# A change to a kernel

A Trainium2 kernel in Tile for eight cores. Each change is traced through the code before it is run; then its result is given, and at the end why.

## The inputs

From the reference program:

~~~python
kernel_name = 'mk_flamingo_gated_d2_seqx_r8_7bd7d8'
~~~

The reference program's inputs, by name, type and shape, before any split over the cores:

~~~text
x: bfloat16 [4, 256, 256]
ctx_2048: bfloat16 [4, 256, 256]
g_xattn: bfloat16 [2]
g_ffn: bfloat16 [2]
L0_ffn_gate_w: bfloat16 [256, 8]
L0_ffn_w1: bfloat16 [8, 256, 128]
L0_ffn_b1: bfloat16 [8, 128]
L0_ffn_w2: bfloat16 [8, 128, 256]
L0_ffn_b2: bfloat16 [8, 256]
L0_ffn_shared_w1: bfloat16 [256, 256]
L0_ffn_shared_b1: bfloat16 [256]
L0_ffn_shared_w2: bfloat16 [256, 256]
L0_ffn_shared_b2: bfloat16 [256]
L1_ffn_rw1: bfloat16 [256, 128]
L1_ffn_rw2: bfloat16 [128, 8]
L1_ffn_w1: bfloat16 [8, 256, 1024]
L1_ffn_b1: bfloat16 [8, 1024]
L1_ffn_w2: bfloat16 [8, 1024, 256]
L1_ffn_b2: bfloat16 [8, 256]
~~~

## The kernel

This version passes the check below.

~~~python
import numpy as np
import concourse.bass as bass
import concourse.tile as tile
from concourse import mybir
F32 = mybir.dt.float32
BF = mybir.dt.bfloat16
I32 = mybir.dt.int32
U32 = mybir.dt.uint32
ALU = mybir.AluOpType
ACT = mybir.ActivationFunctionType
AX = mybir.AxisListType
P = 128
EN = mybir.EngineType
GROUPS = [list(range(8))]
NEG = -10000.0
def input_shard_spec():
    b = ("core_a", "core_b")
    return {"x": (b, "hbm", None), "ctx_2048": (b, None, None)}
def _tables():
    ident = np.eye(P, dtype=np.float32)
    i = np.arange(P)
    tri = np.where(i[None, :] <= i[:, None], 0.0, NEG).astype(np.float32)
    ind = np.zeros((10, 11 * P), np.float32)
    for r in range(10):
        ind[r, r * P:(r + 1) * P] = 1.0
    for e in range(8):
        ind[e, 10 * P + 32 * (e % 4) + 2 + e // 4] = 1.0
    small = np.zeros((P, 16), np.float32)
    small[:, 0:8] = np.arange(8)
    m = i % 32
    small[:, 8] = np.where(m < 16, 0.25, 0.0)
    small[:, 9] = np.where(m >= 16, 0.25, 0.0)
    small[:, 10] = np.where((m == 16) | (m == 17), 0.0, 0.25)
    small[:, 11] = np.where((m == 0) | (m == 1), 0.0, 0.25)
    small[:, 12] = m == 16
    small[:, 13] = m == 0
    small[:, 14] = m == 17
    small[:, 15] = m == 1
    far = np.array([[NEG if r % 2 == 0 else 0.0] for r in range(8)], np.float32)
    return ident, np.concatenate([tri, tri.T], axis=1), ind, small, far
def kernel(tc: tile.TileContext, ins: dict, outs: list) -> None:
    import ml_dtypes
    nc = tc.nc
    V, S, G, T, SP = nc.vector, nc.scalar, nc.gpsimd, nc.tensor, nc.sync
    out = outs[0]
    bf = ml_dtypes.bfloat16
    ident_t, tri_t, ind_t, small_t, far_t = _tables()
    d_ident = nc.inline_tensor(ident_t, name="d_ident")
    d_tri = nc.inline_tensor(tri_t.astype(bf), name="d_tri")
    d_ind = nc.inline_tensor(ind_t.astype(bf), name="d_ind")
    d_small = nc.inline_tensor(small_t, name="d_small")
    d_far = nc.inline_tensor(far_t, name="d_far")
    with tc.sbuf_pool(name="cst", bufs=1) as C, \
            tc.sbuf_pool(name="wrk", bufs=3) as W, \
            tc.psum_pool(name="ps", bufs=4) as PS, \
            tc.psum_pool(name="po", bufs=2) as PO, \
            tc.psum_pool(name="pt", bufs=2) as PT, \
            tc.manual_schedule(engines={EN.PE, EN.DVE, EN.Activation, EN.Pool, EN.SP}):
        cnt = [0]
        def ct(shape, dt, name=None):
            cnt[0] += 1
            return C.tile(shape, dt, name=name or f"c{cnt[0]}")
        x0 = ct([P, 256], BF, "x0")
        SP.dma_start(out=x0[:], in_=ins["x"][0])
        ctx = ct([P, 2, 256], BF, "ctx")
        S.dma_start(out=ctx[:], in_=ins["ctx_2048"][0].rearrange("(t p) d -> p t d", p=P))
        identf = ct([P, P], F32, "identf")
        SP.dma_start(out=identf[:], in_=d_ident[:, :])
        gg = ct([P, 4], BF, "gg")
        S.dma_start(out=gg[:, 0:2], in_=ins["g_xattn"][:].unsqueeze(0).broadcast_to([P, 2]))
        S.dma_start(out=gg[:, 2:4], in_=ins["g_ffn"][:].unsqueeze(0).broadcast_to([P, 2]))
        S.preload_act_table(ACT.Gelu)
        w1 = ct([P, 8, 2, P], BF, "w1")
        SP.dma_start(out=w1[:], in_=ins["L0_ffn_w1"].rearrange("e (p t) h -> p e t h", t=2))
        sw1 = ct([P, 2, 256], BF, "sw1")
        SP.dma_start(out=sw1[:], in_=ins["L0_ffn_shared_w1"].rearrange("(p t) h -> p t h", t=2))
        small = ct([P, 16], F32, "small")
        SP.dma_start(out=small[:], in_=d_small[:, :])
        iota8 = small[:, 0:8]
        gw = ct([P, 2, 8], BF, "gw")
        SP.dma_start(out=gw[:], in_=ins["L0_ffn_gate_w"].rearrange("(p t) e -> p t e", t=2))
        w2 = ct([P, 8, 256], BF, "w2")
        SP.dma_start(out=w2[:], in_=ins["L0_ffn_w2"].rearrange("e p d -> p e d"))
        ind = ct([10, 11 * P], BF, "ind")
        SP.dma_start(out=ind[:], in_=d_ind[:, :])
        b1r = ct([10, P], BF, "b1r")
        SP.dma_start(out=b1r[0:8, :], in_=ins["L0_ffn_b1"][:, :])
        SP.dma_start(out=b1r[8:10, :], in_=ins["L0_ffn_shared_b1"].rearrange("(t p) -> t p", p=P))
        fb1 = ct([8, 8, P], BF, "fb1")
        SP.dma_start(out=fb1[:], in_=ins["L1_ffn_b1"].rearrange("e (t p) -> t e p", p=P))
        pid = SP.partition_id()
        ctx2 = ct([P, 2, 256], BF, "ctx2")
        SP.dma_start(out=ctx2[:, 0, :], in_=ins["ctx_2048"][0][bass.ds((pid % 2) * P, P), :])
        SP.dma_start(out=ctx2[:, 1, :], in_=ins["ctx_2048"][0][bass.ds((1 - pid % 2) * P, P), :])
        far = ct([P, 1], F32, "far")
        SP.dma_start(out=far[:], in_=d_far[bass.ds(pid, 1), :].broadcast_to([P, 1]))
        fw1, fw2 = [], []
        def load_fw2(e):
            a = ct([P, 8, 256], BF, f"fw2_{e}")
            SP.dma_start(out=a[:], in_=ins["L1_ffn_w2"][e].rearrange("(t p) d -> p t d", p=P))
            fw2.append(a)
        sw2 = ct([P, 2, 256], BF, "sw2")
        SP.dma_start(out=sw2[:], in_=ins["L0_ffn_shared_w2"].rearrange("(t p) d -> p t d", p=P))
        load_fw2(0)
        tri = ct([P, 2, P], BF, "tri")
        SP.dma_start(out=tri[:].rearrange("p a b -> p (a b)"), in_=d_tri[:, :])
        b2r = ct([9, 256], BF, "b2r")
        SP.dma_start(out=b2r[0:8, :], in_=ins["L0_ffn_b2"][:, :])
        SP.dma_start(out=b2r[8:9, :], in_=ins["L0_ffn_shared_b2"][:].unsqueeze(0))
        load_fw2(1)
        fb2 = ct([8, 256], BF, "fb2")
        SP.dma_start(out=fb2[:], in_=ins["L1_ffn_b2"][:, :])
        load_fw2(2)
        rw1 = ct([P, 2, P], BF, "rw1")
        SP.dma_start(out=rw1[:], in_=ins["L1_ffn_rw1"].rearrange("(p t) h -> p t h", t=2))
        rw2 = ct([P, 8], BF, "rw2")
        SP.dma_start(out=rw2[:], in_=ins["L1_ffn_rw2"][:, :])
        for e in range(3, 8):
            load_fw2(e)
        for e in range(8):
            a = ct([P, 2, 1024], BF, f"fw1_{e}")
            SP.dma_start(out=a[:], in_=ins["L1_ffn_w1"][e].rearrange("(p t) h -> p t h", t=2))
            fw1.append(a)
        cut = (slice(0, P), slice(P, 2 * P))
        def stats(n, tag):
            st = ct([P, 6 * n + 3], F32, f"st{tag}")
            G.memset(st[:, 6 * n:6 * n + 2], 0.0)
            G.memset(st[:, 6 * n + 2:], 256 * 1e-5)
            return st
        def aggr(st, tag):
            mv = W.tile([P, 2], F32, name=f"mv{tag}")
            V.bn_aggr(mv[:], st)
            rs = W.tile([P, 1], F32, name=f"rs{tag}")
            G.tensor_tensor(rs[:], mv[:, 1:2], neghalf[:], ALU.pow)
            return mv, rs
        def norm_transposed(xin, mv, rs, tag, order):
            xn = ct([P, 256], F32, f"xn{tag}")
            V.tensor_scalar(xn[:], xin, mv[:, 0:1], rs[:], ALU.subtract, ALU.mult)
            xT = [ct([P, P], BF, f"xT{tag}{t}") for t in range(2)]
            xTf = [ct([P, P], (BF, F32)[order], f"xTf{tag}{t}") for t in range(2)]
            pts = [PT.tile([P, P], F32, name=f"ptn{tag}{t}", tag="pt") for t in range(2)]
            for t in range(2):
                T.transpose(pts[t][:], xn[:, t::2], identf[:])
            for dst in ((xT,), (xTf, xT))[order]:
                S.copy(dst[0][:], pts[0][:])
                V.tensor_copy(dst[1][:], pts[1][:])
            for t in range(2 - 2 * order):
                V.tensor_tensor(xTf[t][:], pts[t][:], xT[t][:], ALU.subtract)
            return xT, xTf
        BIG = 2.0 ** 20 + 1.0
        LOW = 1.5 * 2.0 ** 14
        def round_fp8(v, o, n, tag):
            d = ct([P, n], F32, f"rd{tag}")
            q = ct([P, n], F32, f"rq{tag}")
            return q[:], (lambda: V.scalar_tensor_tensor(d[:], v, BIG, v, ALU.mult, ALU.subtract),
                    lambda: V.scalar_tensor_tensor(q[:], v, BIG, d[:], ALU.mult, ALU.subtract),
                    lambda: V.tensor_scalar(o, q[:], LOW, LOW, ALU.add, ALU.subtract))
        def indices(lg, s8, tag):
            ix = W.tile([P, 8], U32, name=f"ix{tag}")
            V.max_index(ix[:], s8, lg)
            return ix
        idle = ct([P, 512], BF, "idle")
        def keep_warm(n, pool=PT, tag="pt"):
            pw = pool.tile([P, 512], F32, name="pw", tag=tag)
            for _ in range(n):
                T.matmul(pw[:], lhsT=idle[:, 0:P], rhs=idle[:], start=True, stop=True)
        ones = ct([P, P], BF, "ones")
        gate = ct([P, 10], F32, "gate")
        identb = ct([P, P], BF, "identb")
        ident = identb[:]
        neghalf = ct([P, 1], F32, "neghalf")
        G.memset(neghalf[:], -0.5)
        st0 = stats(1, "0")
        G.memset(idle[:], 0.0)
        G.memset(ones[:], 1.0)
        G.memset(gate[:, 8:10], 2.0)
        G.tensor_copy(identb[:], identf[:])
        low = ct([P, 1], F32, "low")
        G.memset(low[:], LOW)
        lown = ct([P, 1], F32, "lown")
        G.memset(lown[:], -LOW)
        V.bn_stats(st0[:, 0:6], x0[:])
        mv0, rs0 = aggr(st0[:], "0")
        cen = ct([P, 256], F32, "cen")
        V.tensor_scalar(cen[:], x0[:], mv0[:, 0:1], None, ALU.subtract)
        rsl = ct([P, 1], F32, "rsl")
        G.tensor_scalar(rsl[:], rs0[:], 448.0 / 1e-4, None, ALU.mult)
        cam = ct([P, 4], BF, "cam")
        V.tensor_reduce(cam[:], ctx[:].rearrange("p t (b k) -> p (t b) k", k=P), AX.X, ALU.max, apply_absolute_value=True)
        keep_warm(7, PS, "ps")
        pa = PT.tile([4, P], BF, name="pa", tag="pt")
        T.transpose(pa[:], cam[:], ident)
        keep_warm(1, PS, "ps")
        xam = ct([P, 2], F32, "xam")
        V.tensor_reduce(xam[:], cen[:].rearrange("p (b k) -> p b k", k=P), AX.X, ALU.max, apply_absolute_value=True)
        xr = ct([P, 2], F32, "xr")
        V.reciprocal(xr[:], xam[:])
        cm = ct([4, 1], BF, "cm")
        V.tensor_reduce(cm[:], pa[:], AX.X, ALU.max)
        pb = PO.tile([P, 4], F32, name="pb", tag="po")
        T.matmul(pb[:], lhsT=cm[:].broadcast_to([4, P]), rhs=identb[0:4, 0:4], start=True, stop=True)
        keep_warm(9)
        xsc = ct([P, 2], F32, "xsc")
        V.tensor_scalar(xsc[:], xr[:], 448.0, rsl[:], ALU.mult, ALU.min)
        xv = ct([P, 256], F32, "xv")
        V.tensor_scalar(xv[:, cut[0]], cen[:, cut[0]], xsc[:, 0:1], None, ALU.mult)
        S.activation(xv[:, cut[1]], cen[:, cut[1]], ACT.Copy, scale=xsc[:, 1:2])
        csf = ct([P, 4], F32, "csf")
        V.tensor_scalar(csf[:], pb[:], 1e-6, 1.0 / 448.0, ALU.max, ALU.mult)
        crc = ct([P, 4], F32, "crc")
        V.reciprocal(crc[:], csf[:])
        cmx = ct([1, 1], F32, "cmx")
        wide = ct([1, 1], I32, "wide")
        cv = ct([P, 4, P], F32, "cv")
        cq = ct([P, 4, P], BF, "cq")
        xs = ct([P, 2], F32, "xs")
        G.tensor_scalar(xs[:], xam[:], rs0[:], 1e-4, ALU.mult, ALU.max)
        xs4 = ct([P, 2], F32, "xs4")
        G.tensor_scalar(xs4[:], xs[:], 1.0 / 448.0, None, ALU.mult)
        xw = ct([P, 256], F32, "xw")
        S.activation(xw[:], xv[:], ACT.Copy, scale=BIG)
        xd = ct([P, 256], F32, "xd")
        G.tensor_tensor(xd[:], xw[:], xv[:], ALU.subtract)
        xe = ct([P, 256], F32, "xe")
        G.tensor_tensor(xe[:], xw[:], xd[:], ALU.subtract)
        for i in range(2):
            V.tensor_scalar(cv[:, i, :], ctx[:, 0, cut[i]], crc[:, i:i + 1], None, ALU.mult)
            S.activation(cv[:, 2 + i, :], ctx[:, 1, cut[i]], ACT.Copy, scale=crc[:, 2 + i:3 + i])
        tg = ct([P, 4], F32, "tg")
        S.activation(tg[:], gg[:], ACT.Tanh)
        csg = ct([P, 4], F32, "csg")
        S.activation(csg[:], csf[:], ACT.Copy, scale=tg[:, 0:1])
        sc4 = ct([P, 2, 2], F32, "sc4")
        (rc0q, rc0), (_, rc1) = [round_fp8(cv[:, 2 * n:2 * n + 2, :].rearrange("p a k -> p (a k)"),
                        cq[:, 2 * n:2 * n + 2, :].rearrange("p a k -> p (a k)"), 256, f"c{n}") for n in range(2)]
        rc = [rc0, rc1]
        cq0 = ct([P, 2, P], F32, "cq0")
        for k, n in ((0, 0), (1, 0), (0, 1), (1, 1)):
            rc[n][k]()
        S.activation(cq0[:].rearrange("p a k -> p (a k)"), rc0q, ACT.Identity, bias=low[:])
        for k in range(2):
            S.activation(sc4[:, :, k], csg[:, k::2], ACT.Copy, scale=xs4[:, k:k + 1])
        xq = ct([P, 256], BF, "xq")
        V.tensor_scalar(xq[:], xe[:], LOW, LOW, ALU.add, ALU.subtract)
        rc[1][2]()
        px = []
        def pair_transposed(src, idn, copy, dt, tag):
            p = PS.tile([P, 2, P], dt, name="pq", tag="ps")
            for b in range(2):
                T.transpose(p[:, b, :], src[b], idn)
            a = ct([P, 2, P], BF, f"qT{tag}")
            copy(a[:], p[:])
            return a
        cqT0 = pair_transposed([cq0[:, b, :] for b in range(2)], identf[:],
                               lambda o, p: S.activation(o, p, ACT.Identity, bias=lown[:]), F32, "c0")
        xqT = pair_transposed([xq[:, cut[b]] for b in range(2)], ident, V.tensor_copy, BF, "x")
        cqT1 = pair_transposed([cq[:, 2 + b, :] for b in range(2)], ident, V.tensor_copy, BF, "c1")
        cqT = [cqT0, cqT1]
        for n in range(2):
            p = PO.tile([P, 2, P], F32, name="px", tag="po")
            for b in range(2):
                T.matmul(p[:, b, :], lhsT=xqT[:, b, :], rhs=cqT[n][:, b, :], start=True, stop=True)
            px.append(p)
        bK = ct([P, 2], F32, "bK")
        pk = PS.tile([P, 2, 2, P], BF, name="pk", tag="ps")
        for j in range(2):
            for a in range(2):
                T.transpose(pk[:, j, a, :], ctx2[:, a, cut[j]], ident)
        kk1 = ct([P, 2, 2, 2, P], BF, "kk1")
        keep_warm(3)
        phs = []
        for blk, n in ((0, 4), (1, 4), (2, 2)):
            ph = PS.tile([P, 4, P], F32, name=f"ph{blk}", tag="ps")
            T.matmul(ph[:, 0:n, :], lhsT=b1r[:], rhs=ind[:, blk * 512:blk * 512 + n * P], start=True, stop=False)
            phs.append(ph)
        keep_warm(2, PO, "po")
        x1a = ct([P, 256], F32, "x1a")
        x1 = ct([P, 256], F32, "x1")
        st1 = stats(2, "1")
        def product(n, b):
            prev, o = ((x0, x1a), (x1a, x1))[b]
            V.scalar_tensor_tensor(o[:, cut[n]], px[n][:, b, :], sc4[:, n, b:b + 1], prev[:, cut[n]], ALU.mult, ALU.add)
        product(0, 0)
        product(1, 0)
        product(0, 1)
        product(1, 1)
        V.bn_stats(st1[:, 0:6], x1[:, cut[0]])
        V.bn_stats(st1[:, 6:12], x1[:, cut[1]])
        V.scalar_tensor_tensor(bK[:], small[:, 14:16], far[:], small[:, 12:14], ALU.mult, ALU.add)
        for a in range(2):
            for r in range(2):
                S.activation(kk1[:, :, r, a, :], pk[:, :, a, :], ACT.Identity, scale=small[:, 10 + r:11 + r],
                             bias=(small[:, 12 + r:13 + r], bK[:, r:r + 1])[a])
        st2 = stats(1, "2")
        st3 = stats(4, "3")
        gwf = ct([P, 2, 8], F32, "gwf")
        G.tensor_copy(gwf[:], gw[:])
        vaug = ct([P, 2, 16, 17], BF, "vaug")
        G.memset(vaug[:, :, :, 16:17], 1.0)
        xeo = ct([P, 576], BF, "xeo")
        G.memset(xeo[:], 0.0)
        mv1, rs1 = aggr(st1[:], "1")
        V.tensor_reduce(cmx[:], csf[0:1, :], AX.X, ALU.max)
        V.tensor_scalar(wide[:], cmx[:], 3.75 / 448.0, None, ALU.is_gt)
        G.memset(xeo[:, 17:529].rearrange("p (n c) -> p n c", c=32)[:, :, 0], 1.0)
        gbz = ct([P, 8, 8, 32], BF, "gbz")
        G.memset(gbz[:], 0.0)
        G.tensor_copy(vaug[:, :, :, 0:16], ctx2[:].rearrange("p t (h d) -> p t h d", d=16))
        xT1, xTf1 = norm_transposed(x1[:], mv1, rs1, "1", 1)
        def hidden0(blk, n):
            for i in range(n):
                e = blk * 4 + i
                for t in range(2):
                    wt = w1[:, e, t, :] if e < 8 else sw1[:, t, (e - 8) * P:(e - 7) * P]
                    T.matmul(phs[blk][:, i, :], lhsT=wt, rhs=xT1[t][:], start=False, stop=(i == n - 1 and t == 1))
        hb = ct([P, 10, P], BF, "hb")
        plg = PO.tile([P, 8], F32, name="plg", tag="po")
        for t in range(2):
            T.matmul(plg[:], lhsT=xTf1[t][:], rhs=gwf[:, t, :], start=(t == 0), stop=(t == 1))
        hidden0(0, 4)
        hidden0(1, 4)
        hidden0(2, 2)
        pgb = PT.tile([P, 8, 8], BF, name="pgb", tag="pt")
        for e in range(8):
            T.transpose(pgb[:, e, :], fb1[:, e, :], ident[0:8, 0:8])
        s8 = ct([P, 8], F32, "s8")
        V.max(s8[:], plg[:])
        ixf = indices(plg[:], s8[:], "0")
        df = ct([P, 1], F32, "df")
        V.tensor_tensor(df[:], s8[:, 0:1], s8[:, 1:2], ALU.subtract)
        th = ct([P, 1], F32, "th")
        S.activation(th[:], df[:], ACT.Tanh, scale=0.5)
        S.activation(hb[:, 0:4, :], phs[0][:], ACT.Gelu)
        S.activation(hb[:, 4:8, :], phs[1][:], ACT.Gelu)
        S.activation(hb[:, 8:10, :], phs[2][:, 0:2, :], ACT.Gelu)
        gB = ct([P, 8], F32, "gB")
        gD = ct([P, 8], F32, "gD")
        V.tensor_scalar(gB[:], iota8, ixf[:, 1:2], None, ALU.is_equal)
        V.scalar_tensor_tensor(gD[:], iota8, ixf[:, 0:1], gB[:], ALU.is_equal, ALU.subtract)
        V.scalar_tensor_tensor(gate[:, 0:8], gD[:], th[:], gD[:], ALU.add, ALU.mult)
        pgt = PT.tile([10, P], F32, name="pgt", tag="pt")
        T.transpose(pgt[:], gate[:], identf[:])
        keep_warm(2, PS, "ps")
        gateT = ct([10, P], BF, "gateT")
        V.tensor_scalar(gateT[:], pgt[:], 0.5, None, ALU.mult)
        b1T = ct([P, 8, 8], F32, "b1T")
        V.tensor_copy(b1T[:], pgb[:])
        for g in range(2):
            S.activation(gbz[:, 4 * g:4 * g + 4, :, g], pgb[:, 4 * g:4 * g + 4, :], ACT.Gelu)
        S.preload_act_table(ACT.Exp)
        hg = ct([P, 8, P], BF, "hg")
        for e0, e1 in ((0, 4), (4, 6), (6, 8)):
            pg = PS.tile([P, e1 - e0, P], F32, name=f"pg{e0}", tag="ps")
            for e in range(e0, e1):
                T.matmul(pg[:, e - e0, :], lhsT=ind[:, e * P:(e + 1) * P], rhs=gateT[:], start=True, stop=True)
            V.tensor_tensor(hg[:, e0:e1, :], hb[:, e0:e1, :], pg[:], ALU.mult)
        py = PO.tile([P, 256], F32, name="py0", tag="po")
        T.matmul(py[:], lhsT=gateT[0:9, :], rhs=b2r[:], start=True, stop=False)
        for t in range(2):
            T.matmul(py[:], lhsT=hb[:, 8 + t, :], rhs=sw2[:, t, :], start=False, stop=False)
        for e in range(8):
            T.matmul(py[:], lhsT=hg[:, e, :], rhs=w2[:, e, :], start=False, stop=(e == 7))
        x2 = ct([P, 256], F32, "x2")
        V.scalar_tensor_tensor(x2[:], py[:], tg[:, 2:3], x1[:], ALU.mult, ALU.add)
        wide_reg = nc.values_load(wide[:], engines=(EN.PE, EN.DVE, EN.Activation, EN.Pool, EN.SP), min_val=0, max_val=1)
        V.bn_stats(st2[:, 0:6], x2[:])
        mv2, rs2 = aggr(st2[:], "2")
        def queries(j, engines, qe):
            for r, copy in enumerate(engines):
                pe = PT.tile([P, P], BF, name="pe", tag="pt")
                T.transpose(pe[:], xeo[:, 272 * r + j * P:272 * r + (j + 1) * P], ident)
                copy(qe[:, r, :], pe[:])
        def row_maxima():
            nmx = ct([P, 16], F32, "nmx")
            for j in range(2):
                queries(j, (S.copy, V.tensor_copy), qe1)
                for g in range(4):
                    rows = slice(32 * g, 32 * g + 32)
                    ps = PT.tile([P, 2, 2, P], F32, name="psm", tag="pt")
                    T.matmul(ps[:, :, 0, :], lhsT=ident, rhs=tri[:, 0:1, :].broadcast_to([P, 2, P]), start=True, stop=False)
                    for r in range(2):
                        T.matmul(ps[:, r, 0, :], lhsT=qe1[rows, r, :], rhs=kk1[rows, j, r, 0, :], start=False, stop=(r == 1))
                    for r in range(2):
                        T.matmul(ps[:, r, 1, :], lhsT=qe1[rows, r, :], rhs=kk1[rows, j, r, 1, :], start=True, stop=True)
                    h = 8 * j + 2 * g
                    V.tensor_reduce(nmx[:, h:h + 2], ps[:].rearrange("p r a k -> p r (a k)"), AX.X, ALU.max, negate=True)
            cols = xeo[:, 16:528].rearrange("p (r g c) -> p g r c", r=2, c=32)[:, :, :, 0]
            V.tensor_copy(cols, nmx[:].rearrange("p (g r) -> p g r", r=2))
        sps = {}
        def mask_scores(j, g):
            sps[j, g] = PS.tile([P, 2, 2, P], F32, name="pst", tag="ps")
            T.matmul(sps[j, g][:, :, 0, :], lhsT=ident, rhs=tri[:, 1:2, :].broadcast_to([P, 2, P]), start=True, stop=False)
        def scores_t(j, gs, qe):
            for a in range(2):
                for r in range(2):
                    for g in gs:
                        rows = slice(32 * g, 32 * g + 32)
                        T.matmul(sps[j, g][:, r, a, :], lhsT=kk1[rows, j, r, a, :], rhs=qe[rows, r, :],
                                 start=(a == 1), stop=(a == 1 or r == 1))
        pTs = {}
        def weights(j, g):
            pTs[j, g] = ct([P, 2, 2, P], BF, f"pT{j}{g}")
            S.activation(pTs[j, g][:], sps[j, g][:], ACT.Exp)
        pov = {}
        def values(j, g):
            k = 2 * j + g // 2
            if g % 2 == 0:
                pov[k] = PO.tile([P, 4, 17], F32, name="pov", tag="po")
            for r in range(2):
                h = 8 * j + 2 * g + r
                for a in range(2):
                    T.matmul(pov[k][:, h % 4, :], lhsT=pTs[j, g][:, r, a, :], rhs=vaug[:, a, h, :], start=(a == 0), stop=(a == 1))
        x3 = ct([P, 256], F32, "x3")
        rden = ct([P, 16], F32, "rden")
        ov = ct([P, 16, 16], F32, "ov")
        def attended(k):
            hs = slice(4 * k, 4 * k + 4)
            c = slice(64 * k, 64 * k + 64)
            return (lambda: V.reciprocal(rden[:, hs], pov[k][:, :, 16]),
                    lambda: V.scalar_tensor_tensor(ov[:, hs, :], pov[k][:, :, 0:16], tg[:, 1:2],
                                                   rden[:, hs].unsqueeze(2).broadcast_to([P, 4, 16]), ALU.mult, ALU.mult),
                    lambda: V.tensor_tensor(x3[:, c], x2[:, c], ov[:, hs, :].rearrange("p h d -> p (h d)"), ALU.add),
                    lambda: V.bn_stats(st3[:, 6 * k:6 * k + 6], x3[:, c]))
        cvec = ct([P, 2, 256], BF, "cvec")
        pcv = {}
        def constants(g, quarter):
            if quarter == 0:
                pcv[g] = PT.tile([P, 256], F32, name="pcv", tag="pt")
            for t in range(2 * quarter, 2 * quarter + 2):
                for j in range(4):
                    T.matmul(pcv[g][32 * j:32 * j + 32, :], lhsT=gbz[:, 4 * g + j, t, :], rhs=fw2[4 * g + j][:, t, :],
                             start=(t == 0), stop=(t == 7 and g == 1))
            if quarter == 3 and g == 0:
                T.matmul(pcv[0][:], lhsT=ind[0:8, 10 * P:], rhs=fb2[:], start=False, stop=True)
        for quarter in range(4):
            constants(0, quarter)
        S.copy(cvec[:, 0, :], pcv[0][:])
        keep_warm(1)
        V.tensor_scalar(xeo[:].rearrange("p (r c) -> p r c", r=2)[:, :, 0:256].rearrange("p r (g c) -> p r g c", c=32)[:, :, :, 0:16],
                        x2[:].rearrange("p (g r d) -> p r g d", r=2, d=16), mv2[:, 0:1], rs2[:], ALU.subtract, ALU.mult)
        for g in range(4):
            mask_scores(0, g)
        qe0, qe1 = [ct([P, 2, P], BF, f"qe{j}") for j in range(2)]
        queries(0, (S.copy, V.tensor_copy), qe0)
        keep_warm(1, PO, "po")
        with tc.If(wide_reg != 0):
            row_maxima()
            queries(0, (S.copy, V.tensor_copy), qe0)
        scores_t(0, range(4), qe0)
        queries(1, (V.tensor_copy, V.tensor_copy), qe1)
        keep_warm(2)
        for g in range(4):
            weights(0, g)
        for k, gs in enumerate(((0, 1), (2, 3))):
            for g in gs:
                mask_scores(1, g)
            scores_t(1, gs, qe1)
            for g in gs:
                weights(1, g)
            for g in gs:
                values(0, g)
            if k == 0:
                for step in attended(0):
                    step()
        for g in (0, 1):
            values(1, g)
        for steps in zip(attended(1), attended(2)):
            for step in steps:
                step()
        constants(1, 0)
        constants(1, 1)
        for g in (2, 3):
            values(1, g)
        constants(1, 2)
        constants(1, 3)
        for step in attended(3):
            step()
        S.preload_act_table(ACT.Gelu)
        mv3, rs3 = aggr(st3[:], "3")
        V.tensor_tensor(cvec[:, 1, :], pcv[1][:], cvec[:, 0, :], ALU.add)
        keep_warm(7, PS, "ps")
        xT3, xTl3 = norm_transposed(x3[:], mv3, rs3, "3", 0)
        he = {}
        phe = {}
        def hidden_matmuls(e, half):
            if half == 0:
                he[e] = ct([P, 8, P], BF, f"he{e}")
            phe[e, half] = PS.tile([P, 4, P], F32, name="phe", tag="ps")
            for i in range(4):
                ht = half * 4 + i
                for t in range(2):
                    T.matmul(phe[e, half][:, i, :], lhsT=fw1[e][:, t, ht * P:(ht + 1) * P], rhs=xT3[t][:], start=(t == 0), stop=(t == 1))
        def hidden_gelu(e, half, on_act):
            ph = phe[e, half]
            if on_act:
                for i in range(4):
                    ht = half * 4 + i
                    S.activation(he[e][:, ht, :], ph[:, i, :], ACT.Gelu, bias=b1T[:, e, ht:ht + 1])
            else:
                hp = W.tile([P, 4, P], F32, name="hp")
                V.tensor_tensor(hp[:], ph[:], b1T[:, e, half * 4:half * 4 + 4].unsqueeze(2).broadcast_to([P, 4, P]), ALU.add)
                S.activation(he[e][:, half * 4:half * 4 + 4, :], hp[:], ACT.Gelu)
        def hidden_half(e, half, on_act):
            hidden_matmuls(e, half)
            hidden_gelu(e, half, on_act)
        def hidden(e, acts):
            for half in range(2):
                hidden_half(e, half, half in acts)
        accs = [x3]
        cw = ct([P, 4, 32], BF, "cw")
        G.memset(cw[:], 0.0)
        x4 = ct([P, 256], BF, "x4")
        pys = {}
        def project(e):
            pys[e] = PT.tile([P, 256], F32, name="pye", tag="pt")
            for ht in range(8):
                T.matmul(pys[e][:], lhsT=he[e][:, ht, :], rhs=fw2[e][:, ht, :], start=(ht == 0), stop=(ht == 7))
        def accumulate(e):
            o = W.tile([P, 256], F32, name="na1")
            V.scalar_tensor_tensor(o[:], pys[e][:], gr[:, e:e + 1], accs[-1][:], ALU.mult, ALU.add)
            accs.append(o)
        hidden_matmuls(0, 0)
        prh = PO.tile([P, P], F32, name="prh", tag="po")
        for n, (xt, t) in enumerate(((xT3, 0), (xTl3, 0), (xT3, 1), (xTl3, 1))):
            T.matmul(prh[:], lhsT=rw1[:, t, :], rhs=xt[t][:], start=(n == 0), stop=(n == 3))
        rhs = [ct([P, P], (F32, BF, BF)[i], f"rh{i}") for i in range(3)]
        for i in range(2):
            S.activation(rhs[i][:], prh[:], ACT.Gelu)
        G.tensor_tensor(rhs[2][:], rhs[0][:], rhs[1][:], ALU.subtract)
        hidden_gelu(0, 0, False)
        hidden_half(0, 1, False)
        hidden_half(1, 0, False)
        plr = PO.tile([P, 8], F32, name="plr", tag="po")
        for i in (1, 2):
            T.matmul(plr[:], lhsT=rhs[i][:], rhs=rw2[:], start=(i == 1), stop=(i == 2))
        r8 = ct([P, 8], F32, "r8")
        V.max(r8[:], plr[:])
        nh = ct([P, 1], F32, "nh")
        V.tensor_scalar(nh[:], r8[:, 0:1], -0.5, None, ALU.mult)
        tt = ct([P, 8], F32, "tt")
        S.activation(tt[:], r8[:], ACT.Tanh, bias=nh[:], scale=0.5)
        ixr = indices(plr[:], r8[:], "1")
        hidden_half(1, 1, True)
        project(0)
        de = ct([P, 8], F32, "de")
        V.tensor_scalar(de[:], tt[:], -1.0, 1.0, ALU.mult, ALU.add)
        oh = ct([P, 2, 8], BF, "oh")
        for k in range(2):
            V.tensor_scalar(oh[:, k, :], iota8, ixr[:, k:k + 1], None, ALU.is_equal)
        V.reciprocal(de[:], de[:])
        ex = ct([P, 8], F32, "ex")
        esum = ct([P, 1], F32, "esum")
        V.scalar_tensor_tensor(ex[:], tt[:], 1.0, de[:], ALU.add, ALU.mult, accum_out=esum[:])
        hidden_half(2, 0, False)
        rsum = ct([P, 1], F32, "rsum")
        V.reciprocal(rsum[:], esum[:])
        ww = ct([P, 2], F32, "ww")
        V.tensor_scalar(ww[:], ex[:, 0:2], rsum[:], tg[:, 3:4], ALU.mult, ALU.mult)
        rA = ct([P, 8], F32, "rA")
        V.tensor_scalar(rA[:], oh[:, 0, :], ww[:, 0:1], None, ALU.mult)
        gr = ct([P, 8], F32, "gr")
        V.scalar_tensor_tensor(gr[:], oh[:, 1, :], ww[:, 1:2], rA[:], ALU.mult, ALU.add)
        hidden_half(2, 1, True)
        pct = PO.tile([P, 16], F32, name="pct", tag="po")
        T.matmul(pct[:], lhsT=ones[:], rhs=oh[:].rearrange("p k e -> p (k e)"), start=True, stop=True)
        flg = ct([P, 16], BF, "flg")
        V.tensor_copy(flg[:], pct[:])
        flga = ct([P, 8, 16], BF, "flga")
        with tc.collective(replica_groups=GROUPS, shared_outs=[flga[:]], sems=1) as cc:
            (recv,) = cc.sems
            inc = cc.remote_dma_broadcast_einops(flga[:], flg[:], remote_sem=recv, repeat="R p f -> S p R f")
            cc.wait_inc(recv, inc, acquire=[flga[:]])
        project(1)
        accumulate(0)
        hidden(3, ())
        accumulate(1)
        project(2)
        hidden(4, ())
        accumulate(2)
        project(3)
        def weigh_constants():
            m = flga
            for n in (4, 2, 1):
                o = W.tile([P, n, 16], F32, name=f"fm{n}")
                G.tensor_tensor(o[:], m[:, 0:n, :], m[:, n:2 * n, :], ALU.add)
                m = o
            act = W.tile([P, 2, 8], F32, name="act")
            G.tensor_scalar(act[:].rearrange("p k e -> p (k e)"), m[:, 0, :], 1.0, None, ALU.min)
            for k in range(2):
                G.tensor_scalar(act[:, k, :], act[:, k, :], ww[:, k:k + 1], None, ALU.mult)
            cB = W.tile([P, 8], F32, name="cB")
            G.tensor_tensor(cB[:], act[:, 0, :], act[:, 1, :], ALU.add)
            G.tensor_copy(cw[:, :, 2:4], cB[:].rearrange("p (g j) -> p j g", g=2))
            G.tensor_tensor(cw[:, :, 0:2], cB[:].rearrange("p (g j) -> p j g", g=2), gr[:].rearrange("p (g j) -> p j g", g=2), ALU.subtract)
        def transpose_constants():
            pcw = PO.tile([P, P], BF, name="pcw", tag="po")
            T.transpose(pcw[:], cw[:].rearrange("p j i -> p (j i)"), ident)
            cwT = ct([P, P], BF, "cwT")
            S.copy(cwT[:], pcw[:])
            return cwT
        def apply_constants(cwT):
            pyc = PO.tile([P, 256], F32, name="pyc", tag="po")
            T.matmul(pyc[:], lhsT=cwT[:], rhs=cvec[:, 1, :], start=True, stop=True)
            na = W.tile([P, 256], F32, name="na1")
            V.tensor_tensor(na[:], pyc[:], accs[-1][:], ALU.add)
            accs.append(na)
        hidden(5, ())
        accumulate(3)
        weigh_constants()
        project(4)
        hidden(6, ())
        cwT = transpose_constants()
        accumulate(4)
        project(5)
        accumulate(5)
        hidden(7, ())
        apply_constants(cwT)
        project(6)
        accumulate(6)
        py7 = [PS.tile([P, P], F32, name=f"py7{i}", tag="ps") for i in range(2)]
        for hts in (range(4), range(4, 8)):
            for py, c in zip(py7, cut):
                for ht in hts:
                    T.matmul(py[:], lhsT=he[7][:, ht, :], rhs=fw2[7][:, ht, c], start=(ht == 0), stop=(ht == 7))
        for py, c in zip(py7, cut):
            V.scalar_tensor_tensor(x4[:, c], py[:], gr[:, 7:8], accs[-1][:, c], ALU.mult, ALU.add)
        every = ct([P, 8, 256], BF, "every")
        half = [slice(32 * i, 32 * i + 32) for i in range(4)]
        with tc.collective(replica_groups=GROUPS, shared_outs=[every[h, :, :] for h in half], sems=4) as cc:
            incs = [cc.remote_dma_broadcast_einops(every[h, :, :], x4[h, :], remote_sem=sem, repeat="R p f -> S p R f")
                    for h, sem in zip(half, cc.sems)]
            for h, sem, inc in zip(half, cc.sems, incs):
                cc.wait_inc(sem, inc, acquire=[every[h, :, :]])
        for h in half:
            SP.dma_start(out=out.rearrange("b (h p) d -> p (b h) d", p=P)[h, :, :], in_=every[h, :, :])
~~~

## The check

Each version is built for the chip and then run in the instruction-level simulator with its race detector on. The run must end, and the outputs must be finite and agree with the reference within bounds. A version can fail by a data race, a semaphore race, a deadlock, NaN or inf, wrong values, a read of memory that it has not written, or a refusal by the build. The simulator fills memory that was never written with NaN and refuses most reads of bytes that still belong to an earlier tile. Tile gives a tile its slot at its first write; tiles of one tag take their slots in the order in which the code first writes them, while other ready work may be reordered; a deadlock over slots is found when the kernel is built. The race detector takes semaphore waits and drains, with what follows from them, as order. Queue order serves between TensorE's matmuls and transposes, except in the row-tile case below; on another engine it does not order a compute instruction's write after an earlier compute instruction's read, whatever the distance. It also counts as data races, when nothing orders them, two engines on one PSUM bank and 32-partition quadrant, reads included; two matmuls from different row tiles of one tiling mode into one bank and quadrant; and two Pool instructions in which different Q7 cores both read or both write the same 16 partitions, the cores being counted from each operand's start partition. A wait on an engine's compute instruction covers its earlier compute instructions. Most reads of SBUF or PSUM bytes last written under another tensor's name are refused, padding included.

## Change 1, to the kernel above

~~~diff
--- before.py
+++ after.py
@@ -37,7 +37,9 @@
     small[:, 14] = m == 17
     small[:, 15] = m == 1
     far = np.array([[NEG if r % 2 == 0 else 0.0] for r in range(8)], np.float32)
-    return ident, np.concatenate([tri, tri.T], axis=1), ind, small, far
+    m = i % 64
+    block = np.where(m[:, None] <= np.concatenate([i, i[:64]])[None, :], 0.0, NEG).astype(np.float32)
+    return ident, np.concatenate([tri, block], axis=1), ind, small, far
 def kernel(tc: tile.TileContext, ins: dict, outs: list) -> None:
     import ml_dtypes
     nc = tc.nc
@@ -99,11 +101,14 @@
             a = ct([P, 8, 256], BF, f"fw2_{e}")
             SP.dma_start(out=a[:], in_=ins["L1_ffn_w2"][e].rearrange("(t p) d -> p t d", p=P))
             fw2.append(a)
+        ctxs = ct([P, 256], BF, "ctxs")
+        SP.dma_start(out=ctxs[0:64, :], in_=ins["ctx_2048"][0][bass.ds((pid % 2) * P + 64, 64), :])
+        SP.dma_start(out=ctxs[64:128, :], in_=ins["ctx_2048"][0][bass.ds((pid % 2) * P, 64), :])
         sw2 = ct([P, 2, 256], BF, "sw2")
         SP.dma_start(out=sw2[:], in_=ins["L0_ffn_shared_w2"].rearrange("(t p) d -> p t d", p=P))
         load_fw2(0)
-        tri = ct([P, 2, P], BF, "tri")
-        SP.dma_start(out=tri[:].rearrange("p a b -> p (a b)"), in_=d_tri[:, :])
+        tri = ct([P, P + 192], BF, "tri")
+        SP.dma_start(out=tri[:], in_=d_tri[:, :])
         b2r = ct([9, 256], BF, "b2r")
         SP.dma_start(out=b2r[0:8, :], in_=ins["L0_ffn_b2"][:, :])
         SP.dma_start(out=b2r[8:9, :], in_=ins["L0_ffn_shared_b2"][:].unsqueeze(0))
@@ -305,7 +310,9 @@
         G.memset(xeo[:, 17:529].rearrange("p (n c) -> p n c", c=32)[:, :, 0], 1.0)
         gbz = ct([P, 8, 8, 32], BF, "gbz")
         G.memset(gbz[:], 0.0)
-        G.tensor_copy(vaug[:, :, :, 0:16], ctx2[:].rearrange("p t (h d) -> p t h d", d=16))
+        G.tensor_copy(vaug[:, 1, :, 0:16], ctx2[:, 1, :].rearrange("p (h d) -> p h d", d=16))
+        G.tensor_copy(vaug[:, 0, ::2, 0:16], ctx2[:, 0, :].rearrange("p (h d) -> p h d", d=16)[:, ::2, :])
+        G.tensor_copy(vaug[:, 0, 1::2, 0:16], ctxs[:].rearrange("p (h d) -> p h d", d=16)[:, 1::2, :])
         xT1, xTf1 = norm_transposed(x1[:], mv1, rs1, "1", 1)
         def hidden0(blk, n):
             for i in range(n):
@@ -377,7 +384,7 @@
                 for g in range(4):
                     rows = slice(32 * g, 32 * g + 32)
                     ps = PT.tile([P, 2, 2, P], F32, name="psm", tag="pt")
-                    T.matmul(ps[:, :, 0, :], lhsT=ident, rhs=tri[:, 0:1, :].broadcast_to([P, 2, P]), start=True, stop=False)
+                    T.matmul(ps[:, :, 0, :], lhsT=ident, rhs=tri[:, 0:P].unsqueeze(1).broadcast_to([P, 2, P]), start=True, stop=False)
                     for r in range(2):
                         T.matmul(ps[:, r, 0, :], lhsT=qe1[rows, r, :], rhs=kk1[rows, j, r, 0, :], start=False, stop=(r == 1))
                     for r in range(2):
@@ -388,18 +395,27 @@
             V.tensor_copy(cols, nmx[:].rearrange("p (g r) -> p g r", r=2))
         sps = {}
         def mask_scores(j, g):
-            sps[j, g] = PS.tile([P, 2, 2, P], F32, name="pst", tag="ps")
-            T.matmul(sps[j, g][:, :, 0, :], lhsT=ident, rhs=tri[:, 1:2, :].broadcast_to([P, 2, P]), start=True, stop=False)
+            sps[j, g] = PS.tile([P, 448], F32, name="pst", tag="ps")
+            T.matmul(sps[j, g][:, 256:448], lhsT=ident, rhs=tri[:, P:P + 192], start=True, stop=False)
+        def row_block(r, last):
+            k = 64 * (r ^ last)
+            return slice(k, k + 64)
         def scores_t(j, gs, qe):
-            for a in range(2):
+            for part in (1, 2, 0):
                 for r in range(2):
                     for g in gs:
                         rows = slice(32 * g, 32 * g + 32)
-                        T.matmul(sps[j, g][:, r, a, :], lhsT=kk1[rows, j, r, a, :], rhs=qe[rows, r, :],
-                                 start=(a == 1), stop=(a == 1 or r == 1))
+                        if part == 0:
+                            T.matmul(sps[j, g][:, P * r:P * r + P], lhsT=kk1[rows, j, r, 1, :], rhs=qe[rows, r, :], start=True, stop=True)
+                        elif part == 1:
+                            T.matmul(sps[j, g][row_block(r, 0), 256:384], lhsT=kk1[rows, j, r, 0, 0:64], rhs=qe[rows, r, :],
+                                     start=False, stop=False)
+                        else:
+                            T.matmul(sps[j, g][row_block(r, 1), 384:448], lhsT=kk1[rows, j, r, 0, 64:P], rhs=qe[rows, r, 64:P],
+                                     start=False, stop=True)
         pTs = {}
         def weights(j, g):
-            pTs[j, g] = ct([P, 2, 2, P], BF, f"pT{j}{g}")
+            pTs[j, g] = ct([P, 448], BF, f"pT{j}{g}")
             S.activation(pTs[j, g][:], sps[j, g][:], ACT.Exp)
         pov = {}
         def values(j, g):
@@ -408,8 +424,10 @@
                 pov[k] = PO.tile([P, 4, 17], F32, name="pov", tag="po")
             for r in range(2):
                 h = 8 * j + 2 * g + r
-                for a in range(2):
-                    T.matmul(pov[k][:, h % 4, :], lhsT=pTs[j, g][:, r, a, :], rhs=vaug[:, a, h, :], start=(a == 0), stop=(a == 1))
+                T.matmul(pov[k][:, h % 4, :], lhsT=pTs[j, g][:, P * r:P * r + P], rhs=vaug[:, 1, h, :], start=True, stop=False)
+                first, last = row_block(r, 0), row_block(r, 1)
+                T.matmul(pov[k][64:P, h % 4, :], lhsT=pTs[j, g][last, 384:448], rhs=vaug[last, 0, h, :], start=False, stop=False)
+                T.matmul(pov[k][:, h % 4, :], lhsT=pTs[j, g][first, 256:384], rhs=vaug[first, 0, h, :], start=False, stop=True)
         x3 = ct([P, 256], F32, "x3")
         rden = ct([P, 16], F32, "rden")
         ov = ct([P, 16, 16], F32, "ov")
@@ -442,7 +460,6 @@
             mask_scores(0, g)
         qe0, qe1 = [ct([P, 2, P], BF, f"qe{j}") for j in range(2)]
         queries(0, (S.copy, V.tensor_copy), qe0)
-        keep_warm(1, PO, "po")
         with tc.If(wide_reg != 0):
             row_maxima()
             queries(0, (S.copy, V.tensor_copy), qe0)
~~~

### Trace

1. The diff, hunk by hunk.
 - `_tables`: `m` is rebound to `i % 64`, and `tri.T` gives way to `block`, [128, 192]. The table becomes [128, 320].
 - Loads: new `ctxs` [128, 256] BF, filled by two SP DMAs. `tri` becomes [P, 320].
 - `vaug`: one Pool copy becomes three, with the odd heads of block 0 taken from `ctxs`.
 - `row_maxima`: its mask operand is now `tri[:, 0:P].unsqueeze(1)`.
 - `mask_scores`/`scores_t`: the "ps" tile becomes [P, 448]. Columns 0:256 hold block 1, and 256:448 hold block 0 packed by `row_block`.
 - `weights`: `pTs` becomes [P, 448].
 - `values`: three matmuls per head into "po" instead of two.
 - One `keep_warm(1, PO, "po")` is removed.

2. Table. `small` is finished before `m` is rebound, so it is unchanged. `block[row, col]` is 0 where `row % 64 <= col` for col 0..127, and where `row % 64 <= col - 128` for col 128..191. The DMA `tri[:]` from `d_tri[:, :]` is 320 columns on both sides. Row 70 has `row % 64` = 6 in either part. The first part admits queries 6..127. The second part stands for key 70 and admits queries 70..127. Both are causal.

3. `ctxs`. Partitions 0..63 get context rows `(pid % 2) * P + 64` onward, and 64..127 get rows `(pid % 2) * P` onward. For odd pid these are 192..255 and 128..191, inside 256 rows. All 128 partitions and 256 columns are written before the Pool copy reads them, and Tile sets that wait. This is block 0 of `ctx2` with its halves swapped.

4. Space per partition: `ctxs` adds 512 bytes and `tri` adds 128. Eight `pTs` tiles shrink from 1024 to 896 bytes, saving 1024. The sum falls.

5. `vaug`. The copies write `[:, 1, :, 0:16]`, `[:, 0, ::2, 0:16]` and `[:, 0, 1::2, 0:16]`: all 32 slots of 16 columns, each once. Column 16 keeps the memset of 1.0. Sources and destinations are SBUF with a partition dimension and two free ones. All start at partition 0, so core k always meets its own 16 partitions, and no two different cores share any.

6. `row_maxima` operand: `tri[:, 0:P]` broadcast to [P, 2, P] names the same values as `tri[:, 0:1, :]` did, since the table's first 128 columns are still `tri`.

7. Scores, j=0, g=0. The tile is 448 × 4 = 1792 bytes, within one 2 KiB bank. The mask writes 256:448 on all 128 partitions with `start=True`.
 - Part 1, r=0: `row_block(0, 0)` is 0:64, keys 0..63, queries 0..127 at 256:384. r=1: `row_block(1, 0)` is 64:128, same keys.
 - Part 2, r=0: `row_block(0, 1)` is 64:128, keys 64..127, queries 64..127 at 384:448. r=1 goes to 0:64.
 - Part 0 writes 0:128 and 128:256, block 1.
 Every element of [P, 448] is written. The dropped corner, keys 64..127 against queries 0..63, is wholly masked.

8. Does part 0's `start=True` destroy the masked sums? The Trainium skill's PSUM page says `first_mm` clears the bits of the whole bank on the written quadrants, not the data. Part 0 comes last in `(1, 2, 0)`, when nothing more accumulates into 256:448. Before that, the mask's bits are set on all four quadrants over 256:448, so parts 1 and 2 add. Each quadrant also sees `stop=True` from a part 2 matmul. This closes.

9. Row tiles in `scores_t`. For g=3, `lhsT` and `rhs` start at partition 96 with K=32. M=64 with output start 0 or 64 gives a column tile at 0 or 64. Within bank `sps[j, g]` the only 32-row tile is that of g; the other user, the mask, is a full 128-row matmul. Different g go to different banks. The r=0 and r=1 outputs of one part lie in different quadrants. Row tiles of one mode do not meet in a bank here.

10. Values, j=0, g=0, r=0, h=0. The full matmul uses `pTs[:, 0:128]` and `vaug[:, 1, 0]` with `start=True`, setting bits on all quadrants. `last` is 64:128: weights `[64:128, 384:448]`, K=64, M=64, output 64:128, so keys 64..127 reach queries 64..127. Head 0 is even, so `vaug[64:128, 0, 0]` holds keys 64..127 from `ctx2`. `first` is 0:64: K=64, M=128, all queries.
 r=1, h=1: `last` is 0:64, and `vaug[0:64, 0, 1]` comes from `ctxs`, which holds keys 64..127 there. `first` is 64:128 with keys 0..63. The last head, h=15, follows the odd pattern. The operands of each matmul share a start partition, and the outputs start at 0 or 64.

11. Do these collide in the `pov` bank? For h=0 the `last` matmul uses rows 64..127 and `first` uses rows 0..63; both touch quadrants 2 and 3 and the same 17 columns. That is a pair from different row tiles. The stated condition is one tiling mode. `last` is a 64-row by 64-column tile and `first` a 64-row by 128-column tile, so by tile size the modes differ. The Trainium skill states the collision only for tiles of one mode and does not say how two 64-row modes with different column sizes are ordered. If the mode were counted by rows alone, this pair would be a race.

12. Same-mode pairs: `last` of h=0 (row tile 64) and `last` of h=1 (row tile 0) share mode, bank and quadrants 2, 3. Between them stands the full K=128 matmul of h=1, which uses every row and writes the same bank. Queue order puts it after the first and before the second, since neither step crosses from one row tile to a disjoint one. The `first` pair of h=0 and h=1 has that full matmul between as well. From h=1 to h=2, the full matmul of h=2 separates again. So the same-mode pairs are chained.

13. Accumulation in `pov`: each head's `start=True` clears bits of the bank, but earlier heads there are complete, because `values` finishes h before h+1. The final `first` matmul covers all 128 partitions with `stop=True`.

14. Removed `keep_warm(1, PO, "po")`: its `pw` tile has no reader. Without it the two "po" slots are claimed by `pov[0]`, `pov[1]` and so on in the same code order, each reader following. The four `mask_scores(0, g)` calls still take the four "ps" slots, released by their Exp. Those for j=1 come after `weights(0, g)` of all g. No cycle appears.

15. `weights` reads [P, 448] of PSUM, all written (step 7), on ScalarE into bf16 SBUF. `attended` reads `pov[k][:, :, 16]`, whose denominator includes the ones column for the three partial products. Values agree with the earlier arithmetic up to summation order.

16. Weighing. Masks, key placement, written bits, slots and space all close. The riskiest new access is the `last`/`first` pair into one `pov` bank, rows 64..127 against rows 0..63. It closes on `pov[k][64:P, h % 4, :]` with 64 weight columns against `pov[k][:, h % 4, :]` with 128: two tiling modes, with the full matmul separating the same-mode ones. The forecast is a pass, with a data race in `values` as the remaining risk.

Verdict before the run: it passes the check (chance of passing: 66 in 100).

### Result

The version failed with a data race.

~~~text
concourse.bass_interp.WorkerRaceCondition: Worker process crashed during simulation: 1 (exit code 1), 2 (exit code 1), 3 (exit code 1), 4 (exit code 1), 5 (exit code 1), 6 (exit code 1), 7 (exit code 1), 8 (exit code 1)
Worker 1 raised bass_rust.PsumBankConflict: PSUM bank conflict (core 0): PE WRITE(pov_698) and the earlier PE WRITE(pov_698) both use PSUM bank 4, partitions 64-95, and nothing orders them: the earlier instruction is PE instruction #351 and engine PE is only synchronized with PE instructions through #315. PSUM collision: two Tensor Engine matmuls from different row tiles (stationary operands at SBUF partitions 64 and 0, tiling mode 64x64) write the same PSUM bank quadrant (partitions 64-127 and 64-127) without ordering. The PE array runs different row tiles of one tiling mode concurrently; on  [cut]
Prior Instruction I-700 :  PE Matmult out=[dt.float32@pov_698_set+4352:[[68, 64], [1, 17]]] in=[dt.bfloat16@vaug_363_set+34816:[[544, 64], [1, 17]], dt.bfloat16@pT00_670_set+29056:[[448, 64], [1, 64]]] start_tensor_calc=False stop_tensor_calc=False tile_size=(64, 64) tile_position=(64, 64) ldweights=False  layer=timed_kernel
Current Instruction I-703 :  PE Matmult out=[dt.float32@pov_698_set+4369:[[68, 64], [1, 17]]] in=[dt.bfloat16@vaug_363_set+17:[[544, 64], [1, 17]], dt.bfloat16@pT00_670_set+384:[[448, 64], [1, 64]]] start_tensor_calc=False stop_tensor_calc=False tile_size=(64, 64) tile_position=(0, 64) ldweights=False  layer=timed_kernel
Prior Instruction Traceback:
File "kernel.py", line 478, in kernel
values(0, g)
File "kernel.py", line 429, in values
T.matmul(pov[k][64:P, h % 4, :], lhsT=pTs[j, g][last, 384:448], rhs=vaug[last, 0, h, :], start=False, stop=False)
~~~

## Trying a fix

The message names two `last` matmuls of `values(0, 0)`. Prior I-700 is head 0: row tile 64, output partitions 64-127. Current I-703 is head 1: row tile 0, same partitions, bank and mode 64x64. Step 12 took the full matmul between them for order, but queue order does not serve across row tiles of one mode in one bank and quadrant, and PE is synchronized only through #315; the rest is cut. `row_block` swaps the halves by parity while all four heads share `pov[k]`. The `first` matmuls repeat the slip with row tiles 0 and 64. A repair must keep opposite row tiles of a mode in different banks. One tile per parity does so and keeps the packed scores. Both in "po" would exhaust its two slots before `attended(1)`, so odd heads take "pt".

~~~diff
--- before.py
+++ after.py
@@ -422,11 +422,12 @@
             k = 2 * j + g // 2
             if g % 2 == 0:
-                pov[k] = PO.tile([P, 4, 17], F32, name="pov", tag="po")
+                pov[k, 0] = PO.tile([P, 2, 17], F32, name="pov", tag="po")
+                pov[k, 1] = PT.tile([P, 2, 17], F32, name="povo", tag="pt")
             for r in range(2):
                 h = 8 * j + 2 * g + r
-                T.matmul(pov[k][:, h % 4, :], lhsT=pTs[j, g][:, P * r:P * r + P], rhs=vaug[:, 1, h, :], start=True, stop=False)
+                T.matmul(pov[k, r][:, g % 2, :], lhsT=pTs[j, g][:, P * r:P * r + P], rhs=vaug[:, 1, h, :], start=True, stop=False)
                 first, last = row_block(r, 0), row_block(r, 1)
-                T.matmul(pov[k][64:P, h % 4, :], lhsT=pTs[j, g][last, 384:448], rhs=vaug[last, 0, h, :], start=False, stop=False)
-                T.matmul(pov[k][:, h % 4, :], lhsT=pTs[j, g][first, 256:384], rhs=vaug[first, 0, h, :], start=False, stop=True)
+                T.matmul(pov[k, r][64:P, g % 2, :], lhsT=pTs[j, g][last, 384:448], rhs=vaug[last, 0, h, :], start=False, stop=False)
+                T.matmul(pov[k, r][:, g % 2, :], lhsT=pTs[j, g][first, 256:384], rhs=vaug[first, 0, h, :], start=False, stop=True)
         x3 = ct([P, 256], F32, "x3")
         rden = ct([P, 16], F32, "rden")
@@ -435,7 +436,13 @@
             hs = slice(4 * k, 4 * k + 4)
             c = slice(64 * k, 64 * k + 64)
-            return (lambda: V.reciprocal(rden[:, hs], pov[k][:, :, 16]),
-                    lambda: V.scalar_tensor_tensor(ov[:, hs, :], pov[k][:, :, 0:16], tg[:, 1:2],
-                                                   rden[:, hs].unsqueeze(2).broadcast_to([P, 4, 16]), ALU.mult, ALU.mult),
+            parity = [slice(4 * k + r, 4 * k + 4, 2) for r in range(2)]
+            def invert():
+                for r in range(2):
+                    V.reciprocal(rden[:, parity[r]], pov[k, r][:, :, 16])
+            def scale():
+                for r in range(2):
+                    V.scalar_tensor_tensor(ov[:, parity[r], :], pov[k, r][:, :, 0:16], tg[:, 1:2],
+                                           rden[:, parity[r]].unsqueeze(2).broadcast_to([P, 2, 16]), ALU.mult, ALU.mult)
+            return (invert, scale,
                     lambda: V.tensor_tensor(x3[:, c], x2[:, c], ov[:, hs, :].rearrange("p h d -> p (h d)"), ALU.add),
                     lambda: V.bn_stats(st3[:, 6 * k:6 * k + 6], x3[:, c]))
~~~

Each bank now sees one row tile per mode: even heads 64 for `last` and 0 for `first`, odd heads the reverse. The pair of different modes in one head raised no report before I-703. "pt" serves the odd tiles of k=0, 1, 2, then `pcv[1]`, then k=3; each claim follows the readers of the tile it replaces. No bank is added. The remaining risks are the stepped head slices and a later fault that the first stop hid; a pass is likely. Chance of passing: 86 in 100.

The patched version passed the check.

The run confirms that one tile per head parity clears the report. The patch cures the fault and keeps the packed scores; the patched version was not run on a chip. It gives up one reciprocal and one multiply per four heads, which become two each, and puts odd heads on "pt" beside `pcv[1]`. "A repair must keep" is too strong: a semaphore wait between the pairs would also do. "Each bank" holds per `pov` tile only.

## Why change 1 failed

The check withdraws queue order across row tiles of one tiling mode that write one bank and quadrant. The Trainium skill's PSUM page gives a wider limit: different row tiles cannot access one bank at the same time, and software must keep them apart. Before the change every matmul in `values` contracted all 128 partitions, so no row tiles met. Disjoint columns do not help.

The PSUM page measures such pairs as error 1004 from 4 fp32 columns, and these have 17. No run shown here tests whether the full-array matmul between them separates this pair on silicon, so harm on a chip is unclear.

The trace in hindsight. Step 12 went wrong where it wrote "Queue order puts it after the first and before the second". It assumed that a full K=128 matmul between two row tiles passes an order from one to the other. No rule cited there says so, and the printed `values` has no semaphore wait between its matmuls. Reading `row_block(r, 1)` for r=0 and r=1 against the one `pov[k]` bank was enough to show the pair.

The same step also cleared the `first` matmuls of heads 0 and 1. They are likely the same fault, but the run stopped earlier and none tested them alone. The patched version puts both pairs in separate banks.

Step 11 excused the pair of unequal tile sizes. Such pairs remain in the patched version, which passed, so the check accepts them. Its "only for tiles of one mode" is too narrow: the limit on row tiles given above names no mode. The pass therefore does not show that these pairs are safe on a chip. Step 16 repeats step 12's error. Step 9's "lie in different quadrants" holds for parts 1 and 2 only: part 0 writes all four quadrants for both values of r, which is harmless because both matmuls come from the same row tile.

To carry over. When a change splits a contraction into row tiles, list every pair of different row positions of one tiling mode that write the same PSUM bank and quadrant, at disjoint columns too. Do not count a full-array matmul between them as order.
